# A change to a kernel

A Trainium2 kernel in Tile. Each change is traced through the code before it is run; then its result is given, and at the end why.

## The inputs

The reference program's inputs, by name, type and shape:

~~~text
x: float32 [16, 1024, 256]
adj: int32 [16, 1024, 1024]
L0_gnn_Wq: float32 [256, 256]
L0_gnn_bq: float32 [256]
L0_gnn_Wk: float32 [256, 256]
L0_gnn_bk: float32 [256]
L0_gnn_Wv: float32 [256, 256]
L0_gnn_bv: float32 [256]
L0_gnn_Wo: float32 [256, 256]
L0_gnn_bo: float32 [256]
L1_gnn_a_0: float32 [256, 1]
L1_gnn_a_1: float32 [256, 1]
L1_gnn_a_2: float32 [256, 1]
L1_gnn_a_3: float32 [256, 1]
~~~

## The kernel

This version passes the check below.

~~~python
from contextlib import ExitStack
import concourse.bass as bass
import concourse.tile as tile
from concourse import mybir
from concourse.masks import make_identity
from concourse._compat import with_exitstack
F32 = mybir.dt.float32
F32R = mybir.dt.float32r
BF16 = mybir.dt.bfloat16
I32 = mybir.dt.int32
U16 = mybir.dt.uint16
AF = mybir.ActivationFunctionType
ALU = mybir.AluOpType
AX = mybir.AxisListType
P = 128
HEADS = 8
HD = 32
GROUP = 4
N_KINDS = 4
EPS = 1e-5
SLOPE = 0.2
NEG_INF = -9000000000000000.0
MASKED = -1e30
KIND = 1
FLOOR = 1e28
@with_exitstack
def gnn_kernel(
    ctx: ExitStack,
    tc: tile.TileContext,
    x: bass.AP,
    adj: bass.AP,
    wq: bass.AP,
    bq: bass.AP,
    wk: bass.AP,
    bk: bass.AP,
    wv: bass.AP,
    bv: bass.AP,
    wo: bass.AP,
    bo: bass.AP,
    a_0: bass.AP,
    a_1: bass.AP,
    a_2: bass.AP,
    a_3: bass.AP,
    out: bass.AP,
):
    nc = tc.nc
    B, N, D = x.shape
    NT = N // P
    NC = D // P
    SCALE = HD ** (-0.5)
    HALF = 512
    LAG = NT + 1
    LEAD = NT + 1
    const = ctx.enter_context(tc.tile_pool(name="const", bufs=1))
    graph = ctx.enter_context(tc.tile_pool(name="graph", bufs=2))
    keys = ctx.enter_context(tc.tile_pool(name="keys", bufs=1))
    work = ctx.enter_context(tc.tile_pool(name="work", bufs=2))
    ptp = ctx.enter_context(tc.tile_pool(name="ptp", bufs=5))
    dram = ctx.enter_context(tc.tile_pool(name="dram", bufs=2, space=bass.MemoryType.DRAM))
    small = ctx.enter_context(tc.tile_pool(name="small", bufs=4))
    ps_s = ctx.enter_context(tc.tile_pool(name="ps_s", bufs=1, space=bass.MemoryType.PSUM))
    ps_e = ctx.enter_context(tc.tile_pool(name="ps_e", bufs=1, space=bass.MemoryType.PSUM))
    ps_tr = ctx.enter_context(tc.tile_pool(name="ps_tr", bufs=2, space=bass.MemoryType.PSUM))
    ps_acc = ctx.enter_context(tc.tile_pool(name="ps_acc", bufs=2, space=bass.MemoryType.PSUM))
    ident = const.tile([P, P], F32, name="ident")
    make_identity(nc, ident)
    bq_t = const.tile([P, NC], F32, name="bq_t")
    bk_t = const.tile([P, NC], F32, name="bk_t")
    a_t = const.tile([P, NC, N_KINDS], F32, name="a_t")
    with nc.allow_non_contiguous_dma(reason="a few hundred elements, once"):
        nc.sync.dma_start(out=bq_t, in_=bq.rearrange("(c p) -> p c", p=P))
        nc.sync.dma_start(out=bk_t, in_=bk.rearrange("(c p) -> p c", p=P))
        for k, a in enumerate((a_0, a_1, a_2, a_3)):
            nc.sync.dma_start(out=a_t[:, :, k], in_=a.rearrange("(c p) o -> p (c o)", p=P))
    bv_t = const.tile([P, D], F32, name="bv_t")
    bo_t = const.tile([P, D], F32, name="bo_t")
    nc.sync.dma_start(out=bv_t, in_=bv.partition_broadcast(P))
    nc.sync.dma_start(out=bo_t, in_=bo.partition_broadcast(P))
    def transposed_weight(w, name):
        rows = work.tile([P, NC, D], F32, tag="p", name=f"{name}_rows", bufs=4)
        nc.sync.dma_start(out=rows, in_=w.rearrange("(c p) f -> p c f", p=P))
        wt = const.tile([P, NC, D], F32, name=name)
        tr = ps_tr.tile([P, 4, P], F32, tag="tr", name=f"{name}_tr")
        for fc in range(NC):
            for oc in range(NC):
                nc.tensor.transpose(tr[:, fc * NC + oc, :], rows[:, oc, fc * P : (fc + 1) * P], ident)
        nc.vector.tensor_copy(wt.rearrange("p c f -> p (c f)"), tr.rearrange("p c f -> p (c f)"))
        return wt
    wqT = transposed_weight(wq, "wqT")
    wkT = transposed_weight(wk, "wkT")
    wvT = transposed_weight(wv, "wvT")
    woT = transposed_weight(wo, "woT")
    def norm_of(mv, n, tag):
        g = nc.gpsimd
        shape = [P, n]
        ve = small.tile(shape, F32, tag=f"ve{tag}")
        g.tensor_scalar(ve, mv[:, :, 1], EPS, None, ALU.add)
        half = small.tile(shape, F32, tag=f"half{tag}")
        g.tensor_scalar(half, ve, -0.5, None, ALU.mult)
        first = small.tile(shape, I32, tag=f"first{tag}")
        g.tensor_scalar(first, ve.bitcast(I32), -0.5, float(0x5F3759DF), ALU.mult, ALU.add)
        r = small.tile(shape, F32, tag=f"r{tag}")
        g.tensor_copy(r, first.bitcast(F32))
        for _ in range(3):
            sq = small.tile(shape, F32, tag=f"sq{tag}")
            g.tensor_tensor(sq, r, r, ALU.mult)
            g.tensor_tensor(sq, sq, half, ALU.mult)
            g.tensor_scalar(sq, sq, 1.5, None, ALU.add)
            g.tensor_tensor(r, r, sq, ALU.mult)
        shift = small.tile(shape, F32, tag=f"shift{tag}")
        g.tensor_tensor(shift, mv[:, :, 0], r, ALU.mult)
        g.tensor_scalar(shift, shift, -1.0, None, ALU.mult)
        return r, shift
    def stats_of(xt, mv):
        st = small.tile([P, nc.vector.BN_STATS_DIM], F32, tag="bnst")
        nc.vector.bn_stats(out=st, in_=xt)
        nc.vector.bn_aggr(out=mv, in_=st)
    qds, kds, vs, keysets = {}, {}, {}, {}
    class Piece:
        def __init__(self, b, first, n=1):
            self.b, self.first, self.n = b, first, n
            self.cols = slice(first * P, (first + n) * P)
            self.tags = ("xin", "h0", "hT", "hi", "lo") if n == 1 else ("adj", "p", "qt", "p", "p")
        def buffer(self, i, shape, dtype=F32, bufs=2):
            tag = self.tags[i]
            return work.tile(shape, dtype, tag=tag, name=tag, bufs=4 if tag == "p" else bufs)
        def load(self):
            self.x = self.buffer(0, [P, self.n, D])
            nc.sync.dma_start(
                out=self.x, in_=x[self.b, self.cols, :].rearrange("(t p) d -> p t d", p=P)
            )
        def stats(self):
            mv = small.tile([P, self.n, nc.vector.BN_AGGR_DIM], F32, tag=f"mv0{self.n}")
            for t in range(self.n):
                stats_of(self.x[:, t, :], mv[:, t, :])
            self.norm = norm_of(mv, self.n, f"0{self.n}")
        def normed(self):
            r, shift = self.norm
            self.h = self.buffer(1, [P, self.n, D])
            for t in range(self.n):
                nc.scalar.activation(
                    self.h[:, t, :], self.x[:, t, :], AF.Relu,
                    bias=shift[:, t : t + 1], scale=r[:, t : t + 1],
                )
        def turn(self):
            self.hT = self.buffer(2, [P, NC, self.n * P])
            for c in range(NC):
                if c == 0 or self.n > 1:
                    tr = ps_acc.tile([P, NC if self.n == 1 else self.n, P], F32, tag="acc", name="trn0")
                for t in range(self.n):
                    nc.tensor.transpose(
                        tr[:, c if self.n == 1 else t, :], self.h[:, t, c * P : (c + 1) * P], ident
                    )
                if self.n > 1:
                    nc.scalar.copy(self.hT[:, c, :], tr.rearrange("p t n -> p (t n)"))
            if self.n == 1:
                nc.scalar.copy(self.hT, tr)
        def project(self, which, oc):
            wT, bias = ((wkT, bk_t), (wqT, bq_t))[which]
            b, w = self.b, self.n * P
            if b not in kds:
                kds[b] = dram.tile([NC, GROUP, 2, 2, HD, N], F32, tag="kd", name=f"kd_{b}")
            if b not in qds and which == 1:
                qds[b] = dram.tile([NC, GROUP, 2, HD, N], F32, tag="qd", name=f"qd_{b}")
            ps = ps_acc.tile([P, w], F32, tag="acc", name="proj")
            for fc in range(NC):
                nc.tensor.matmul(
                    ps,
                    lhsT=wT[:, fc, oc * P : (oc + 1) * P],
                    rhs=self.hT[:, fc, :],
                    start=(fc == 0),
                    stop=(fc == NC - 1),
                )
            hi = self.buffer(3, [P, w], F32R, 4)
            lo = self.buffer(4, [P, w], F32R, 4)
            nc.scalar.activation(hi, ps, AF.Identity, bias=bias[:, oc : oc + 1])
            nc.vector.scalar_tensor_tensor(
                lo, ps, bias[:, oc : oc + 1], hi.bitcast(F32), ALU.add, ALU.subtract
            )
            for part, src in enumerate((hi, lo)):
                rows = src.bitcast(F32)
                if which == 0:
                    for twice in range(2):
                        nc.sync.dma_start(out=kds[b][oc, :, part, twice, :, self.cols], in_=rows)
                else:
                    nc.sync.dma_start(out=qds[b][oc, :, part, :, self.cols], in_=rows)
        def values(self):
            b = self.b
            if b not in vs:
                vs[b] = graph.tile([P, NT, D], F32, tag="v", name=f"v_{b}")
            for t in range(self.n):
                ps = ps_acc.tile([P, D], F32, tag="acc", name="vproj")
                for fc in range(NC):
                    nc.tensor.matmul(
                        ps,
                        lhsT=self.hT[:, fc, t * P : (t + 1) * P],
                        rhs=wvT[:, fc, :],
                        start=(fc == 0),
                        stop=(fc == NC - 1),
                    )
                nc.vector.tensor_tensor(vs[b][:, self.first + t, :], ps, bv_t, ALU.add)
    def load_key(b, h):
        kt = keys.tile([P, N], F32R, tag=f"k{h}", name=f"k{h}_{b}")
        nc.sync.dma_start(
            out=kt.bitcast(F32),
            in_=kds[b][h // GROUP, h % GROUP].rearrange("l w d n -> (l w d) n"),
        )
        keysets.setdefault(b, {})[h] = kt
    h1s, h1Ts, x1ds = {}, {}, {}
    kinds_seen = const.tile([P, B * NT], F32, name="kinds_seen")
    class Attend:
        def __init__(self, b, t):
            self.b, self.t = b, t
            self.rows = slice(t * P, (t + 1) * P)
            self.probs, self.turned = {}, {}
        def load_queries(self):
            self.qt = work.tile([P, HEADS, P], F32R, tag="qt")
            for twice in range(2):
                nc.sync.dma_start(
                    out=self.qt[twice * 2 * HD : (twice + 1) * 2 * HD].bitcast(F32),
                    in_=qds[self.b].rearrange("c r l d n -> (l d) (c r) n")[:, :, self.rows],
                )
        def load(self):
            self.adj = work.tile([P, N], I32, tag="adj")
            nc.sync.dma_start(out=self.adj, in_=adj[self.b, self.rows, :])
            self.xb = work.tile([P, D], F32, tag="xb")
            nc.sync.dma_start(out=self.xb, in_=x[self.b, self.rows, :])
        def mask(self):
            code = work.tile([P, N], BF16, tag="code0", bufs=1)
            nc.gpsimd.tensor_scalar(code, self.adj, 5.0, -1.0, ALU.min, ALU.max)
            nc.gpsimd.tensor_tensor(self.xb, self.xb, bo_t, ALU.add)
            self.code = code
        def flag(self):
            return kinds_seen[:, self.b * NT + self.t : self.b * NT + self.t + 1]
        def mask_scores(self):
            code = self.code
            nc.vector.tensor_reduce(self.flag(), code, AX.X, ALU.max)
            self.neg = work.tile([P, N], BF16, tag="neg")
            nc.vector.tensor_scalar(self.neg, code, 0.0, MASKED, ALU.is_equal, ALU.mult)
            self.sums = small.tile([P, HEADS], F32, tag="sums")
            self.oT = work.tile([P, NC, P], F32, tag="oT")
        def scores(self, h):
            self.ps = ps_s.tile([P, N], F32, tag="s", name="s")
            for nh in range(N // HALF):
                cols = slice(nh * HALF, (nh + 1) * HALF)
                nc.tensor.matmul(
                    self.ps[:, cols],
                    lhsT=self.qt[:, h, :],
                    rhs=keysets[self.b][h][:, cols],
                    start=True,
                    stop=True,
                )
        def softmax_max(self, h):
            p = work.tile([P, N], F32, tag="p", bufs=4)
            self.nmx = small.tile([P, 1], F32, tag="nmx")
            nc.vector.tensor_tensor_reduce(
                out=p, in0=self.ps, in1=self.neg, scale=-SCALE, scalar=FLOOR,
                op0=ALU.add, op1=ALU.min, accum_out=self.nmx,
            )
            self.probs[h] = p
        def softmax_exp(self, h):
            p = self.probs[h]
            nc.scalar.activation(
                p, p, AF.Exp, bias=self.nmx, scale=-1.0, accum_out=self.sums[:, h : h + 1]
            )
        def turn(self, h, half):
            if half == 0:
                self.turned[h] = ptp.tile([P, NT, P], F32, tag="pT", name="pT")
            turn_half(self.probs[h], self.turned[h], half)
        def reciprocals(self, g):
            rec = small.tile([P, GROUP], F32, tag="rec")
            nc.vector.tensor_scalar(rec, self.sums[:, g * GROUP : (g + 1) * GROUP], 1e-30, None, ALU.max)
            nc.vector.reciprocal(rec, rec)
            self.wide = work.tile([P, GROUP, HD], F32, tag="wide", bufs=1)
            nc.vector.tensor_copy(self.wide, rec.unsqueeze(2).to_broadcast([P, GROUP, HD]))
        def turn_reciprocals(self):
            wide = self.wide
            tr = ps_acc.tile([P, P], F32, tag="acc", name="trr")
            nc.tensor.transpose(tr, wide.rearrange("p g d -> p (g d)"), ident)
            self.recT = work.tile([P, P], F32, tag="recT", bufs=1)
            nc.scalar.copy(self.recT, tr)
        def combine(self, g):
            heads = range(g * GROUP, (g + 1) * GROUP)
            self.o = ps_acc.tile([P, P], F32, tag="acc", name="o")
            for j in range(NT):
                for h in heads:
                    r = slice((h % GROUP) * HD, (h % GROUP + 1) * HD)
                    nc.tensor.matmul(
                        self.o[r, :],
                        lhsT=vs[self.b][:, j, h * HD : (h + 1) * HD],
                        rhs=self.turned[h][:, j, :],
                        start=(j == 0),
                        stop=(j == NT - 1),
                    )
        def combined(self, g):
            nc.vector.tensor_tensor(self.oT[:, g, :], self.o, self.recT, ALU.mult)
        def output(self):
            self.y = ps_acc.tile([P, D], F32, tag="acc", name="y")
            for g in range(NC):
                nc.tensor.matmul(
                    self.y, lhsT=self.oT[:, g, :], rhs=woT[:, g, :], start=(g == 0), stop=(g == NC - 1)
                )
        def residual(self):
            if self.t == 0:
                h1s[self.b] = graph.tile([P, NT, D], F32, tag="h1", name=f"h1_{self.b}")
                h1Ts[self.b] = graph.tile([P, NC, N], F32, tag="h1T", name=f"h1T_{self.b}")
            self.x1 = work.tile([P, D], F32, tag="x1")
            nc.vector.tensor_tensor(self.x1, self.y, self.xb, ALU.add)
            mv = small.tile([P, 1, nc.vector.BN_AGGR_DIM], F32, tag="mv1")
            stats_of(self.x1, mv[:, 0, :])
            self.norm = norm_of(mv, 1, "1")
            if self.t == 0:
                x1ds[self.b] = dram.tile([N, D], F32, tag=f"x1d{self.b}", name=f"x1d_{self.b}", bufs=1)
            nc.sync.dma_start(out=x1ds[self.b][self.rows, :], in_=self.x1)
        def normed(self):
            r, shift = self.norm
            nc.scalar.activation(
                h1s[self.b][:, self.t, :], self.x1, AF.Relu, bias=shift[:, 0:1], scale=r[:, 0:1]
            )
        def turn_normed(self):
            tr = ps_acc.tile([P, NC, P], F32, tag="acc", name="trn")
            for c in range(NC):
                nc.tensor.transpose(tr[:, c, :], h1s[self.b][:, self.t, c * P : (c + 1) * P], ident)
            nc.scalar.copy(h1Ts[self.b][:, :, self.rows], tr)
    def turn_half(p, pT, half, copy=nc.scalar.copy):
        tr = ps_tr.tile([P, 4, P], F32, tag="tr", name="trp")
        for j in range(4):
            jj = half * 4 + j
            nc.tensor.transpose(tr[:, j, :], p[:, jj * P : (jj + 1) * P], ident)
        copy(pT[:, half * 4 : half * 4 + 4, :], tr)
    class Edges:
        def __init__(self, b, t):
            self.b, self.t = b, t
            self.rows = slice(t * P, (t + 1) * P)
        def load(self):
            self.adj = work.tile([P, N], I32, tag="adj")
            nc.sync.dma_start(out=self.adj, in_=adj[self.b, self.rows, :])
        def prepare(self):
            self.code = work.tile([P, N], BF16, tag="code1", bufs=1)
            nc.gpsimd.tensor_scalar(self.code, self.adj, 5.0, 0.0, ALU.min, ALU.max)
            self.ha = work.tile([P, NC, P], F32, tag="ha")
            for c in range(NC):
                nc.gpsimd.tensor_scalar(
                    self.ha[:, c], h1Ts[self.b][:, c, self.rows], a_t[:, c, 0:1], 0.0, ALU.mult, ALU.add
                )
        def mask(self):
            self.neg = work.tile([P, N], BF16, tag="neg1", bufs=1)
            nc.vector.tensor_scalar(self.neg, self.code, float(KIND), MASKED, ALU.not_equal, ALU.mult)
        def score(self, nh):
            cols = slice(nh * HALF, (nh + 1) * HALF)
            if nh == 0:
                self.e = ps_e.tile([P, N], F32, tag="e", name="e")
            for c in range(NC):
                nc.tensor.matmul(
                    self.e[:, cols],
                    lhsT=self.ha[:, c, :],
                    rhs=h1Ts[self.b][:, c, cols],
                    start=(c == 0),
                    stop=(c == NC - 1),
                )
        def softmax_max(self):
            self.sel = work.tile([P, N], F32, tag="sel", bufs=1)
            top = small.tile([P, 1], F32, tag="top")
            nc.vector.tensor_tensor_reduce(
                out=self.sel, in0=self.e, in1=self.neg, scale=-1.0, scalar=3e38,
                op0=ALU.add, op1=ALU.min, accum_out=top,
            )
            self.nmx = small.tile([P, 1], F32, tag="nmx1")
            nc.vector.scalar_tensor_tensor(self.nmx, top, SLOPE, top, ALU.mult, ALU.min)
            nc.vector.scalar_tensor_tensor(self.sel, self.sel, SLOPE, self.sel, ALU.mult, ALU.min)
        def softmax_exp(self):
            self.total = small.tile([P, 1], F32, tag="total")
            nc.scalar.activation(
                self.sel, self.sel, AF.Exp, bias=self.nmx, scale=-1.0, accum_out=self.total
            )
            self.x1 = work.tile([P, D], F32, tag="x1b")
            nc.sync.dma_start(out=self.x1, in_=x1ds[self.b][self.rows, :])
        def turn(self, half):
            if half == 0:
                self.pT = ptp.tile([P, NT, P], F32, tag="pT1", name="pT1", bufs=1)
            turn_half(self.sel, self.pT, half, nc.vector.tensor_copy)
        def gather(self, half):
            if half == 0:
                self.o = ps_e.tile([P, D], F32, tag="e", name="o1")
            for j in range(half * NT // 2, (half + 1) * NT // 2):
                nc.tensor.matmul(
                    self.o, lhsT=self.pT[:, j, :], rhs=h1s[self.b][:, j, :],
                    start=(j == 0), stop=(j == NT - 1),
                )
        def store(self):
            rec = small.tile([P, 1], F32, tag="rec1")
            nc.vector.reciprocal(rec, self.total)
            ot = work.tile([P, D], F32, tag="ot")
            nc.vector.scalar_tensor_tensor(ot, self.o, rec, self.x1, ALU.mult, ALU.add)
            nc.sync.dma_start(out=out[self.b, self.rows, :], in_=ot)
    def layer_1_of_kinds(b):
        h1 = graph.tile([P, NT, D], F32, tag="h1", name=f"h1g_{b}")
        h1T = graph.tile([P, NC, N], F32, tag="h1T", name=f"h1Tg_{b}")
        for t in range(NT):
            rows = slice(t * P, (t + 1) * P)
            xt = work.tile([P, D], F32, tag="x1")
            nc.sync.dma_start(out=xt, in_=x1ds[b][rows, :])
            mv = small.tile([P, 1, nc.vector.BN_AGGR_DIM], F32, tag="mv1")
            stats_of(xt, mv[:, 0, :])
            r, shift = norm_of(mv, 1, "1")
            nc.scalar.activation(h1[:, t, :], xt, AF.Relu, bias=shift[:, 0:1], scale=r[:, 0:1])
            tr = ps_acc.tile([P, NC, P], F32, tag="acc", name="trn")
            for c in range(NC):
                nc.tensor.transpose(tr[:, c, :], h1[:, t, c * P : (c + 1) * P], ident)
            nc.scalar.copy(h1T[:, :, rows], tr)
        for t in range(NT):
            rows = slice(t * P, (t + 1) * P)
            at = work.tile([P, N], I32, tag="adj")
            nc.sync.dma_start(out=at, in_=adj[b, rows, :])
            xt = work.tile([P, D], F32, tag="x1b")
            nc.sync.dma_start(out=xt, in_=x1ds[b][rows, :])
            code = work.tile([P, N], BF16, tag="code1", bufs=1)
            nc.gpsimd.tensor_scalar(code, at, 5.0, 0.0, ALU.min, ALU.max)
            sel = work.tile([P, N], F32, tag="sel", bufs=1)
            nc.vector.memset(sel, NEG_INF)
            for k in range(N_KINDS):
                ha = work.tile([P, NC, P], F32, tag="ha")
                for c in range(NC):
                    nc.gpsimd.tensor_scalar(
                        ha[:, c], h1T[:, c, rows], a_t[:, c, k : k + 1], 0.0, ALU.mult, ALU.add
                    )
                is_k = work.tile([P, N], U16, tag="neg")
                nc.vector.tensor_scalar(is_k, code, float(k + 1), None, ALU.is_equal)
                e = ps_e.tile([P, N], F32, tag="e", name="eg")
                for nh in range(N // HALF):
                    cols = slice(nh * HALF, (nh + 1) * HALF)
                    for c in range(NC):
                        nc.tensor.matmul(
                            e[:, cols], lhsT=ha[:, c, :], rhs=h1T[:, c, cols],
                            start=(c == 0), stop=(c == NC - 1),
                        )
                nc.vector.copy_predicated(sel, is_k, e)
            nc.vector.scalar_tensor_tensor(sel, sel, SLOPE, sel, ALU.mult, ALU.max)
            nmx = small.tile([P, 1], F32, tag="nmx1")
            nc.vector.tensor_reduce(nmx, sel, AX.X, ALU.max, negate=True)
            total = small.tile([P, 1], F32, tag="total")
            nc.scalar.activation(sel, sel, AF.Exp, bias=nmx, scale=1.0, accum_out=total)
            pT = ptp.tile([P, NT, P], F32, tag="pT1", name="pT1g", bufs=1)
            for half in range(2):
                turn_half(sel, pT, half)
            o = ps_acc.tile([P, D], F32, tag="acc", name="og")
            for j in range(NT):
                nc.tensor.matmul(o, lhsT=pT[:, j, :], rhs=h1[:, j, :], start=(j == 0), stop=(j == NT - 1))
            rec = small.tile([P, 1], F32, tag="rec1")
            nc.vector.reciprocal(rec, total)
            ot = work.tile([P, D], F32, tag="ot")
            nc.vector.scalar_tensor_tensor(ot, o, rec, xt, ALU.mult, ALU.add)
            nc.sync.dma_start(out=out[b, rows, :], in_=ot)
    def attend_of(s):
        return Attend(*divmod(s, NT)) if 0 <= s < B * NT else None
    def edges_of(s):
        s -= LAG
        return Edges(*divmod(s, NT)) if 0 <= s < B * NT else None
    def piece_of(s):
        s += LEAD
        return Piece(*divmod(s, NT)) if s < B * NT else None
    with tc.manual_schedule():
        first = [Piece(0, 0, 4), Piece(0, 4, 4), Piece(1, 0)]
        for piece in first:
            piece.load()
        for piece in first:
            piece.stats()
            piece.normed()
        for piece in first:
            piece.turn()
            for which in range(2):
                for oc in range(NC):
                    piece.project(which, oc)
            piece.values()
        now, edge, piece = attend_of(0), None, piece_of(0)
        now.load_queries()
        for h in range(HEADS):
            load_key(0, h)
        now.load()
        now.mask()
        now.mask_scores()
        piece.load()
        was, piece_was = None, None
        for s in range(B * NT + LAG):
            b, t = divmod(s, NT)
            nxt, edge_nxt, piece_nxt = attend_of(s + 1), edges_of(s + 1), piece_of(s + 1)
            for h in range(HEADS):
                turning, th = (now, h - 2) if h >= 2 else (was, HEADS + h - 2)
                if now:
                    now.scores(h)
                    if t == NT - 1 and b + 1 < B:
                        load_key(b + 1, h)
                if h == 1 and was:
                    was.reciprocals(1)
                if h == 3 and was:
                    was.combined(1)
                if h == 5 and now:
                    now.reciprocals(0)
                if h == 7 and now:
                    now.combined(0)
                if now:
                    now.softmax_max(h)
                if turning:
                    turning.turn(th, 0)
                if h < 2 and edge:
                    edge.score(h)
                if h == 2 and was:
                    was.turn_reciprocals()
                if h == 3 and was:
                    was.output()
                if h == 4 and edge:
                    edge.turn(0)
                if h == 5 and edge:
                    edge.gather(0)
                if h == 6 and now:
                    now.turn_reciprocals()
                if h == 7 and edge:
                    edge.gather(1)
                if turning:
                    turning.turn(th, 1)
                if now:
                    now.softmax_exp(h)
                if h < 2 and piece_was:
                    piece_was.project(1, h)
                if h == 2 and was:
                    was.combine(1)
                if h == 3 and piece_was:
                    piece_was.values()
                if h == 4 and edge:
                    edge.turn(1)
                if h == 4 and piece:
                    piece.turn()
                if h == 5 and piece:
                    piece.project(0, 0)
                if h == 6 and now:
                    now.combine(0)
                if h == 7 and was:
                    was.turn_normed()
                if h == 7 and piece:
                    piece.project(0, 1)
                if h == 0 and piece:
                    piece.stats()
                if h == 2 and edge:
                    edge.softmax_max()
                if h == 2 and piece:
                    piece.normed()
                if h == 3 and edge:
                    edge.softmax_exp()
                if h == 3 and was:
                    was.residual()
                if h == 6 and was:
                    was.normed()
                if h == 7 and edge:
                    edge.store()
                if h == 1:
                    if edge_nxt:
                        edge_nxt.load()
                    if nxt:
                        nxt.load()
                if h == 2:
                    if piece_nxt:
                        piece_nxt.load()
                    if edge_nxt:
                        edge_nxt.prepare()
                if h == 4:
                    if edge_nxt:
                        edge_nxt.mask()
                    if nxt:
                        nxt.mask()
                if h == 5 and nxt:
                    nxt.load_queries()
                if h == 6 and nxt:
                    nxt.mask_scores()
            was, now = now, nxt
            edge = edge_nxt
            piece_was, piece = piece, piece_nxt
        seen = small.tile([P, B], F32, tag="seen", bufs=1)
        nc.vector.tensor_reduce(seen, kinds_seen.rearrange("p (b t) -> p b t", t=NT), AX.X, ALU.max)
        seen_d = dram.tile([P, B], F32, tag="seen_d", name="seen_d", bufs=1)
        nc.sync.dma_start(out=seen_d, in_=seen)
        row = small.tile([1, P, B], F32, tag="row", bufs=1)
        nc.sync.dma_start(out=row, in_=seen_d.rearrange("p b -> (p b)").unsqueeze(0))
        top = small.tile([1, B + 1], F32, tag="tops", bufs=1)
        nc.vector.tensor_reduce(top[:, :B], row.rearrange("o p b -> o b p"), AX.X, ALU.max)
        nc.vector.tensor_reduce(top[:, B : B + 1], top[:, :B], AX.X, ALU.max)
        other = small.tile([1, B + 1], I32, tag="other", bufs=1)
        nc.vector.tensor_scalar(other, top, KIND + 0.5, None, ALU.is_gt)
    def found(i):
        return nc.values_load(
            other[0:1, i : i + 1], min_val=0, max_val=1,
            skip_runtime_bounds_check_because="the result of a comparison is 0 or 1",
        )
    with tc.If(found(B) > 0):
        for b in range(B):
            with tc.If(found(b) > 0):
                layer_1_of_kinds(b)
_INS = [
    "x", "adj",
    "L0_gnn_Wq", "L0_gnn_bq", "L0_gnn_Wk", "L0_gnn_bk", "L0_gnn_Wv", "L0_gnn_bv", "L0_gnn_Wo", "L0_gnn_bo",
    "L1_gnn_a_0", "L1_gnn_a_1", "L1_gnn_a_2", "L1_gnn_a_3",
]
def kernel(**inputs):
    import numpy as np
    import concourse.bacc as bacc
    from concourse.bass_utils import run_bass_kernel_spmd
    nc = bacc.Bacc("TRN2", target_bir_lowering=False, num_devices=1)
    arrays, args = {}, []
    for name in _INS:
        a = np.ascontiguousarray(inputs[name])
        arrays[f"in_{name}"] = a
        args.append(nc.dram_tensor(f"in_{name}", a.shape, mybir.dt.from_np(a.dtype), kind="ExternalInput").ap())
    shape = inputs["x"].shape
    args.append(nc.dram_tensor("out_0", shape, F32, kind="ExternalOutput").ap())
    with tile.TileContext(nc) as tc:
        gnn_kernel(tc, *args)
    r = run_bass_kernel_spmd(nc, [arrays], core_ids=[0])
    return r.results[0]["out_0"]
~~~

## The check

Each version is built for the chip and then run in the instruction-level simulator with its race detector on. The run must end, and the outputs must be finite and agree with the reference within bounds. A version can fail by a data race, a semaphore race, a deadlock, NaN or inf, wrong values, a read of memory that it has not written, or a refusal by the build. The simulator fills memory that was never written with NaN and refuses most reads of bytes that still belong to an earlier tile. Tile gives a tile its slot at its first write; tiles of one tag take their slots in the order in which the code first writes them, while other ready work may be reordered; a deadlock over slots is found when the kernel is built.

## Change 1, to the kernel above

~~~diff
--- before.py
+++ after.py
@@ -120,9 +120,11 @@
         def __init__(self, b, first, n=1):
             self.b, self.first, self.n = b, first, n
             self.cols = slice(first * P, (first + n) * P)
-            self.tags = ("xin", "h0", "hT", "hi", "lo") if n == 1 else ("adj", "p", "qt", "p", "p")
+            self.tags = ("xin", "h0", "hT", "hi", "lo") if n == 1 else ("adj", "pT", "qt", "p", "p")
         def buffer(self, i, shape, dtype=F32, bufs=2):
             tag = self.tags[i]
+            if tag == "pT":
+                return ptp.tile(shape, dtype, tag=tag, name=tag)
             return work.tile(shape, dtype, tag=tag, name=tag, bufs=4 if tag == "p" else bufs)
         def load(self):
             self.x = self.buffer(0, [P, self.n, D])
@@ -172,24 +174,30 @@
                     stop=(fc == NC - 1),
                 )
             hi = self.buffer(3, [P, w], F32R, 4)
+            nc.scalar.activation(hi, ps, AF.Identity, bias=bias[:, oc : oc + 1])
+            self.projected = (which, oc, ps, bias, hi)
+        def split(self):
+            which, oc, ps, bias, hi = self.projected
+            b, w = self.b, self.n * P
             lo = self.buffer(4, [P, w], F32R, 4)
-            nc.scalar.activation(hi, ps, AF.Identity, bias=bias[:, oc : oc + 1])
             nc.vector.scalar_tensor_tensor(
                 lo, ps, bias[:, oc : oc + 1], hi.bitcast(F32), ALU.add, ALU.subtract
             )
             for part, src in enumerate((hi, lo)):
                 rows = src.bitcast(F32)
+                queue = nc.scalar if self.n > 1 and part == 1 else nc.sync
                 if which == 0:
                     for twice in range(2):
-                        nc.sync.dma_start(out=kds[b][oc, :, part, twice, :, self.cols], in_=rows)
+                        queue.dma_start(out=kds[b][oc, :, part, twice, :, self.cols], in_=rows)
                 else:
-                    nc.sync.dma_start(out=qds[b][oc, :, part, :, self.cols], in_=rows)
+                    queue.dma_start(out=qds[b][oc, :, part, :, self.cols], in_=rows)
         def values(self):
             b = self.b
             if b not in vs:
                 vs[b] = graph.tile([P, NT, D], F32, tag="v", name=f"v_{b}")
             for t in range(self.n):
                 ps = ps_acc.tile([P, D], F32, tag="acc", name="vproj")
+                self.vproj = ps
                 for fc in range(NC):
                     nc.tensor.matmul(
                         ps,
@@ -198,7 +206,10 @@
                         start=(fc == 0),
                         stop=(fc == NC - 1),
                     )
-                nc.vector.tensor_tensor(vs[b][:, self.first + t, :], ps, bv_t, ALU.add)
+                if self.n > 1:
+                    self.biased(t)
+        def biased(self, t=0):
+            nc.vector.tensor_tensor(vs[self.b][:, self.first + t, :], self.vproj, bv_t, ALU.add)
     def load_key(b, h):
         kt = keys.tile([P, N], F32R, tag=f"k{h}", name=f"k{h}_{b}")
         nc.sync.dma_start(
@@ -252,21 +263,19 @@
                 )
         def softmax_max(self, h):
             p = work.tile([P, N], F32, tag="p", bufs=4)
-            self.nmx = small.tile([P, 1], F32, tag="nmx")
+            nmx = small.tile([P, 1], F32, tag="nmx")
             nc.vector.tensor_tensor_reduce(
                 out=p, in0=self.ps, in1=self.neg, scale=-SCALE, scalar=FLOOR,
-                op0=ALU.add, op1=ALU.min, accum_out=self.nmx,
+                op0=ALU.add, op1=ALU.min, accum_out=nmx,
             )
-            self.probs[h] = p
+            self.probs[h] = (p, nmx)
         def softmax_exp(self, h):
-            p = self.probs[h]
-            nc.scalar.activation(
-                p, p, AF.Exp, bias=self.nmx, scale=-1.0, accum_out=self.sums[:, h : h + 1]
-            )
+            p, nmx = self.probs[h]
+            nc.scalar.activation(p, p, AF.Exp, bias=nmx, scale=-1.0, accum_out=self.sums[:, h : h + 1])
         def turn(self, h, half):
             if half == 0:
                 self.turned[h] = ptp.tile([P, NT, P], F32, tag="pT", name="pT")
-            turn_half(self.probs[h], self.turned[h], half)
+            turn_half(self.probs[h][0], self.turned[h], half)
         def reciprocals(self, g):
             rec = small.tile([P, GROUP], F32, tag="rec")
             nc.vector.tensor_scalar(rec, self.sums[:, g * GROUP : (g + 1) * GROUP], 1e-30, None, ALU.max)
@@ -460,17 +469,21 @@
         s += LEAD
         return Piece(*divmod(s, NT)) if s < B * NT else None
     with tc.manual_schedule():
-        first = [Piece(0, 0, 4), Piece(0, 4, 4), Piece(1, 0)]
-        for piece in first:
+        first = [Piece(0, 0, 4), Piece(0, 4, 4)]
+        piece_was = Piece(1, 0)
+        for piece in (*first, piece_was):
             piece.load()
-        for piece in first:
+        for piece in (*first, piece_was):
             piece.stats()
             piece.normed()
         for piece in first:
             piece.turn()
+        for piece in first:
             for which in range(2):
                 for oc in range(NC):
                     piece.project(which, oc)
+                    piece.split()
+        for piece in first:
             piece.values()
         now, edge, piece = attend_of(0), None, piece_of(0)
         now.load_queries()
@@ -480,16 +493,29 @@
         now.mask()
         now.mask_scores()
         piece.load()
-        was, piece_was = None, None
+        piece_was.turn()
+        for oc in range(NC):
+            piece_was.project(0, oc)
+            piece_was.split()
+        was = None
         for s in range(B * NT + LAG):
             b, t = divmod(s, NT)
             nxt, edge_nxt, piece_nxt = attend_of(s + 1), edges_of(s + 1), piece_of(s + 1)
             for h in range(HEADS):
+                ending, eh = (now, h - 1) if h >= 1 else (was, HEADS - 1)
                 turning, th = (now, h - 2) if h >= 2 else (was, HEADS + h - 2)
                 if now:
                     now.scores(h)
                     if t == NT - 1 and b + 1 < B:
                         load_key(b + 1, h)
+                if h == 0 and piece_was and s > 0:
+                    piece_was.split()
+                if h in (1, 2) and piece_was:
+                    piece_was.split()
+                if h == 4 and piece_was:
+                    piece_was.biased()
+                if h == 6 and piece:
+                    piece.split()
                 if h == 1 and was:
                     was.reciprocals(1)
                 if h == 3 and was:
@@ -500,6 +526,8 @@
                     now.combined(0)
                 if now:
                     now.softmax_max(h)
+                if ending:
+                    ending.softmax_exp(eh)
                 if turning:
                     turning.turn(th, 0)
                 if h < 2 and edge:
@@ -518,8 +546,6 @@
                     edge.gather(1)
                 if turning:
                     turning.turn(th, 1)
-                if now:
-                    now.softmax_exp(h)
                 if h < 2 and piece_was:
                     piece_was.project(1, h)
                 if h == 2 and was:
~~~

### Trace

**Step 1. The hunks in order.**
- `Piece.tags` and `buffer`: for n = 4 the normalised tile `h` moves from `work` tag "p" to `ptp` tag "pT" (5 slots).
- `project` keeps the matmuls and the `hi` activation. The new `split` writes `lo` from `ps` and starts the DMAs, with part 1 of the wide pieces on `nc.scalar`.
- `values` stores `self.vproj`. `biased` does the bias add, at once only for n > 1.
- `softmax_max` and `softmax_exp`: `nmx` is stored with `p` in `self.probs[h]`, and `turn` reads `[0]`.
- Prologue: all turns, then all projections with splits, then values. `Piece(1, 0)` becomes `piece_was` and gets only its key projection there.
- Loop: `split` at h = 0 (s > 0), 1, 2 and 6. `biased` runs at h = 4, and `softmax_exp` one head later through `ending, eh`.

**Step 2. Shapes and the pT tag.** `tr[:, fc * NC + oc, :]` over 4 blocks fits NC = 2 and D = 256, and `turn_half` twice over 4 blocks fits NT = 8 and N = 1024. The wide `h` is [128, 4, 256] F32 = 4096 bytes. `pT` is [128, 8, 128] F32, also 4096 bytes, so the slot size is unchanged. Two wide `h` tiles take two of 5 slots, and both are last read in `piece.turn()` before the loop.

In the loop, head 4 is turned at h = 6 while heads 0 to 3 still await `now.combine(0)`, which comes later in h = 6. That is five live. Head 0 of the next tile is turned at h = 2 while heads 4 to 7 await `was.combine(1)` in that same h. Five again, exactly the bufs count, and no allocation asks for a sixth.

**Step 3. Prologue slots "adj", "qt", "p".** Does turning both wide pieces first need too many `qt` slots? Each `hT` is [128, 2, 512] F32, 4 KiB, with two slots. The third user is `now.load_queries()`, written after both `values()` calls, which are the last readers. The two wide `x` tiles hold both "adj" slots, and `now.load()` follows their readers in `normed`. In "p", `hi` and `lo` alternate over 4 slots, and each `split` follows its `project` directly, so the fifth tile only needs DMAs already issued.

**Step 4. DMA on the scalar queue.** `queue.dma_start(... in_=rows)` with part 1 reads `lo`, F32 to F32 through `bitcast`, so there is no cast. The Trainium skill's DMA page allows ACT as an HWDGE issuer for a plain copy. Could ACT hang? It waits for `lo` on Vector, which needs only `hi`, an earlier ACT instruction. Later reads of `kds` and `qds` now depend on two queues. Those are Tile's DRAM tiles, and every write stands before its reader, so completion waits are generated for both.

**Step 5. Is each `split` paired with the right `project`?** `self.projected` holds a single entry.
- s = 0: `piece_was` = Piece(1,0), already split in the prologue, and h = 0 is skipped by `s > 0`. At the end of h = 0 `project(1, 0)` runs and h = 1 splits it. At the end of h = 1 `project(1, 1)` runs and h = 2 splits it.
- Also at s = 0, `piece` = index 9 = (1,1): `project(0, 0)` at h = 5, split at h = 6, `project(0, 1)` at h = 7.
- s = 1: that piece is `piece_was`, and h = 0 splits (0, 1) before `project(1, 0)` overwrites the entry.
- Last piece for B = 16, (15,7): it is `piece` at s = 118 and `piece_was` at s = 119. At s = 120 both are None, with nothing left unsplit.

No entry is overwritten or split twice.

**Step 6. The keys read at s = 7.** `load_key(b + 1, h)` stands before the h = 0 `split`. Does head 0 read bytes not yet written? `load_key` reads `kds[b][h // GROUP, h % GROUP]`, so heads 0 to 3 read oc = 0, whose last columns were split at s = 6, h = 6. The late split at s = 7, h = 0 writes oc = 1, first read at h = 4. Four heads separate them. Queries: `qds[1]` rows of tile 0 are written at s = 0 and read at s = 7, h = 5. Piece(1,7)'s query rows are written by s = 7, h = 2, and read at s = 14.

**Step 7. PSUM tag "acc", two slots.** It is enough that every allocation finds the last read of the tile two places earlier already written in the code. A steady trip runs:
- h = 0: proj(1,0) takes the slot of `trn` (copied at h = 7). Proj(0,1) was read by `split` at h = 0.
- h = 1: proj(1,1) takes proj(0,1)'s slot.
- h = 2: `trr` takes proj(1,0)'s, split at h = 1. `o` takes proj(1,1)'s, split at the top of h = 2.
- h = 3: `y` takes `trr`'s, and `vproj` takes `o`'s, read by `was.combined(1)` earlier in h = 3.
- h = 4: `trn0` takes `y`'s, read by `residual` at h = 3.
- h = 5: proj(0,0) takes `vproj`'s, read by `biased` at h = 4.
- h = 6: `trr` takes `trn0`'s, and `o` takes proj(0,0)'s, split at the top of h = 6.
- h = 7: `trn` takes `trr`'s, and proj(0,1) takes `o`'s, after `now.combined(0)`.

At s = 0 the `was` tiles are missing. Proj(1,0), proj(1,1) and `vproj` follow one another, and `vproj` needs proj(1,0), split at h = 1. Then `trn0` needs proj(1,1), split at h = 2. At the other end, with pieces gone, there are fewer claims. Every release precedes its claim, so no slot cycle forms.

**Step 8. The delayed exponential.** At h, `p(h)` is written, `ending.softmax_exp(h-1)` runs, then `turning.turn(h-2)`. Head 7 gets its exp at the next h = 0 and is turned at h = 1. Head 6 gets its exp at h = 7 and is turned at h = 0. `p(h)` needs the slot of `p(h-4)`, turned at h - 2. The old shared `self.nmx` would have been overwritten by the next head, but `(p, nmx)` keeps the right one, and 4 `nmx` slots exceed the two live.

For `sums`, `reciprocals(0)` at h = 5 needs exp(3), done at h = 4, and `reciprocals(1)` at h = 1 needs exp(7), done at h = 0. At s = 128 `now` is None: h = 0 gives `(was, 7)`, and later h gives None.

**Step 9. Values and small piece buffers.** `biased()` uses t = 0 and `self.first + t`, the right row block. `vs[1]` is finished for (1,7) at s = 7, h = 4, and first read at s = 8, h = 6. `hT` of Piece(1,0) is last read by `values` at s = 0, h = 3, and the tile needing its slot comes at s = 1, h = 4. `hi` and `lo` have 4 slots each against at most two waiting. `xin` keeps its two: the third load, at s = 0, h = 2, follows Piece(1,0)'s `normed`. `lo` reads one PSUM input plus SBUF `hi` and a pointer scalar, as before.

**Step 10. Weighing.** No fault was found. The tightest new access is `split` reading `ps` a head late in a two-slot tag. It is closed by the calls standing at the top of h = 2 and h = 6, before `was.combine(1)` and `now.combine(0)` claim that slot. Next is the h = 0 split after `load_key`, closed by `h // GROUP`. What remains is how Tile handles DMA semaphores over two queues, which the code leaves to it. The forecast is a pass.

Verdict before the run: it passes the check (chance of passing: 91 in 100).

### Result

The version passed the check. It also gave the right result on a Trainium2 chip.

## Why change 1 passed

A near version deadlocked:

~~~text
DeadlockException: Deadlock detected!
Tile qt_378 (needed by I-379, InstDMACopy from kernel.py::230) is waiting for a slot of tag 'qt' (without tag= or offset=, a tile's tag is its name) of pool 'work' (bufs=2); all of that tag's slots are held by qt_270, qt_283.
Tile vproj_420 (needed by I-421, InstMatmult from kernel.py::202) is waiting for a slot of tag 'acc' of pool 'ps_acc' (bufs=2); all of that tag's slots are held by vproj_412, vproj_416.
If the tiles on a line above must be live at the same time, raise bufs= for their tag or give some of them another tag.
  line 640, in kernel: with tile.TileContext(nc) as tc:
~~~

From that version to this one:

~~~diff
--- before.py
+++ after.py
@@ -484,4 +484,6 @@
                     piece.project(which, oc)
                     piece.split()
+        for piece in first:
+            piece.values()
         now, edge, piece = attend_of(0), None, piece_of(0)
         now.load_queries()
@@ -492,6 +494,4 @@
         now.mask_scores()
         piece.load()
-        for early in first:
-            early.values()
         piece_was.turn()
         for oc in range(NC):
~~~

The easiest place to break is the two-slot `qt` tag in the prologue. Both wide pieces put `hT` there, and `now.load_queries()` is the third claimant. This version writes `for piece in first: piece.values()` before it, so the last readers of both `hT` tiles precede the claim.

The near version ran `early.values()` only after `load_queries`, the key loads, `now.load()`, `now.mask()`, `now.mask_scores()` and `piece.load()`. Its message shows `qt_378` waiting while `qt_270` and `qt_283` hold both slots. The second line shows `vproj_420` waiting on `vproj_412` and `vproj_416`.

The likely link is queue order. The bias adds that free `vproj` stand on Vector behind `mask_scores`. That needs the code from `mask`, which needs the adjacency load, and that load stands on `nc.sync` behind the stuck query load. The message names the two waits but not this middle part.

The rule comes from the message, the stated check and the written order that `tc.manual_schedule()` keeps on each engine: a tile takes its slot at its first write, and under that order a slot must be freed by work not queued behind that write. In the loop the `acc` tag is kept right by `piece_was.split()` at the top of h = 2 and `piece.split()` at the top of h = 6, before the combines.

The trace in hindsight. Step 3 decided it, naming `now.load_queries()` as third user after both `values()` calls. Step 7's slot rotation and step 8's head counts recount correctly. Step 4 is false where it says `lo` "needs only `hi`": it also reads `ps` and `bias` and needs a free "p" slot. The matmuls and DMAs behind those are written earlier, so the conclusion stands. The simulator pass settles the doubt step 10 left about DMA semaphores over two queues for the checker; the separate chip run gave the right result. That doubt rested on builder behaviour not printed.

To carry over. When a prologue is reordered around a tag whose slots are all taken, check that the last readers of the old tiles, and the work that frees their own outputs, are written before the next claimant. Include loads queued behind that claimant on the same issuing engine.
